# A change to a kernel

A Trainium2 kernel in Tile for eight cores. Each change is traced through the code before it is run; then its result is given, and at the end why.

## The reference

~~~python
import numpy as np
import jax
import jax.numpy as jnp
def _softmax(x, axis=-1):
    return jax.nn.softmax(x, axis=axis)
def _gelu(x):
    return jax.nn.gelu(x, approximate=True)
def _silu(x):
    return jax.nn.silu(x)
def _sigmoid(x):
    return jax.nn.sigmoid(x)
def _layernorm(x, axis=-1, eps=1e-05):
    m = jnp.mean(x, axis=axis, keepdims=True)
    v = jnp.var(x, axis=axis, keepdims=True)
    return (x - m) / jnp.sqrt(v + eps)
def _scatter_add(tgt, idx, src, axis=0):
    return tgt.at[idx].add(src)
def _segment_sum(src, seg, n):
    return jax.ops.segment_sum(src, seg, n)
kernel_name = 'mk_adaln_d1_jaxref_r8_7e6d00'
def setup_float32(seed: int=0):
    np.random.seed(seed)
    _w = jnp.asarray
    def _L0_attn_setup():
        import jax, jax.numpy as jnp
        import numpy as np
        B, S, D = (8, 256, 128)
        EPS = 1e-07
        def _loc_weights(steps):
            idx = jnp.arange(steps)
            location = jnp.abs(idx[None, :] - idx[:, None]).astype(jnp.float32)
            lw = 1.0 / (location + EPS) * (location != 0).astype(jnp.float32)
            return lw
        key = jax.random.key(0)
        kx, kw = jax.random.split(key)
        x = jax.random.normal(kx, (B, S, D), dtype=jnp.float32)
        limit = float(np.sqrt(6.0 / (D + D)))
        W = jax.random.uniform(kw, (D, D), dtype=jnp.float32, minval=-limit, maxval=limit)
        b = jnp.zeros((D,), dtype=jnp.float32)
        return {'x': x, 'W': W, 'b': b}
    _L0_attn_in = _L0_attn_setup()
    def _L0_ffn_setup():
        import jax, jax.numpy as jnp
        import numpy as np
        D_MODEL, D_FF, N_EXPERTS, TOP_K = (128, 512, 8, 2)
        BATCH, SEQ = (2, 256)
        key = jax.random.key(0)
        ks = jax.random.split(key, 10)
        s = 0.02
        return {'x': jax.random.normal(ks[0], (BATCH, SEQ, D_MODEL), jnp.float32), 'Wg': jax.random.normal(ks[1], (D_MODEL, N_EXPERTS), jnp.float32) * s, 'W1': jax.random.normal(ks[2], (N_EXPERTS, D_MODEL, D_FF), jnp.float32) * s, 'b1': jnp.zeros((N_EXPERTS, D_FF), jnp.float32), 'W2': jax.random.normal(ks[3], (N_EXPERTS, D_FF, D_MODEL), jnp.float32) * s, 'b2': jnp.zeros((N_EXPERTS, D_MODEL), jnp.float32), 'Ws1': jax.random.normal(ks[4], (D_MODEL, D_FF), jnp.float32) * s, 'bs1': jnp.zeros((D_FF,), jnp.float32), 'Ws2': jax.random.normal(ks[5], (D_FF, D_MODEL), jnp.float32) * s, 'bs2': jnp.zeros((D_MODEL,), jnp.float32)}
    _L0_ffn_in = _L0_ffn_setup()
    _L0_c = _w((lambda *s: np.random.randn(*s).astype(np.float32) * 0.05)(8, 128))
    _L0_wmod = _w((lambda *s: np.random.randn(*s).astype(np.float32) * 0.05)(128, 6 * 128) * 128 ** (-0.5))
    _d = {'L0_attn_x': _L0_attn_in['x'], 'L0_attn_W': _L0_attn_in['W'], 'L0_attn_b': _L0_attn_in['b'], 'L0_ffn_Wg': _L0_ffn_in['Wg'], 'L0_ffn_W1': _L0_ffn_in['W1'], 'L0_ffn_b1': _L0_ffn_in['b1'], 'L0_ffn_W2': _L0_ffn_in['W2'], 'L0_ffn_b2': _L0_ffn_in['b2'], 'L0_ffn_Ws1': _L0_ffn_in['Ws1'], 'L0_ffn_bs1': _L0_ffn_in['bs1'], 'L0_ffn_Ws2': _L0_ffn_in['Ws2'], 'L0_ffn_bs2': _L0_ffn_in['bs2'], 'L0_c': _L0_c, 'L0_wmod': _L0_wmod}
    _x0 = _d['L0_attn_x']
    _d['L0_attn_x'] = jax.random.normal(jax.random.fold_in(jax.random.key(0), 1), (8, 1024, 128), dtype=_x0.dtype)
    del _x0
    return _d
def reference_float32(L0_attn_x, L0_attn_W, L0_attn_b, L0_ffn_Wg, L0_ffn_W1, L0_ffn_b1, L0_ffn_W2, L0_ffn_b2, L0_ffn_Ws1, L0_ffn_bs1, L0_ffn_Ws2, L0_ffn_bs2, L0_c, L0_wmod):
    def _L0_attn_ref(x, W, b):
        import jax, jax.numpy as jnp
        import numpy as np
        B, S, D = (8, 256, 128)
        EPS = 1e-07
        def _loc_weights(steps):
            idx = jnp.arange(steps)
            location = jnp.abs(idx[None, :] - idx[:, None]).astype(jnp.float32)
            lw = 1.0 / (location + EPS) * (location != 0).astype(jnp.float32)
            return lw
        steps = x.shape[1]
        x_tran = jnp.matmul(x, W) + b
        weights = jnp.einsum('bsd,btd->bst', x_tran, x)
        lw = _loc_weights(steps)
        weights = jnp.exp(jnp.tanh(weights * lw))
        off_diag = 1.0 - jnp.eye(steps, dtype=weights.dtype)
        weights = weights * off_diag
        weights = weights / (jnp.sum(weights, axis=-1, keepdims=True) + EPS)
        return jnp.matmul(weights, x)
    def _L0_ffn_ref(x, Wg, W1, b1, W2, b2, Ws1, bs1, Ws2, bs2):
        import jax, jax.numpy as jnp
        import numpy as np
        D_MODEL, D_FF, N_EXPERTS, TOP_K = (128, 512, 8, 2)
        BATCH, SEQ = (2, 256)
        B, S, D = x.shape
        xf = x.reshape(B * S, D)
        T = B * S
        logits = xf @ Wg
        top_vals, top_idx = jax.lax.top_k(logits, TOP_K)
        top_w = jax.nn.softmax(top_vals, axis=-1)
        combine = jnp.zeros((T, N_EXPERTS), x.dtype).at[jnp.arange(T)[:, None], top_idx].add(top_w)
        h = jax.nn.relu(jnp.einsum('td,edf->tef', xf, W1) + b1)
        sparse = jnp.einsum('te,tef,efd->td', combine, h, W2)
        sparse = sparse + combine @ b2
        shared = jax.nn.relu(xf @ Ws1 + bs1) @ Ws2 + bs2
        out = sparse + shared
        return out.reshape(B, S, D)
    x = L0_attn_x
    mod = (_silu(L0_c) @ L0_wmod).reshape(L0_c.shape[0], 6, 1, -1)
    sa, ca, ga, sb, cb, gb = (mod[:, 0], mod[:, 1], mod[:, 2], mod[:, 3], mod[:, 4], mod[:, 5])
    ga = (2 * (ga >= 0) - 1) * jnp.maximum(jnp.abs(ga), 0.25)
    gb = (2 * (gb >= 0) - 1) * jnp.maximum(jnp.abs(gb), 0.25)
    h = _layernorm(x, axis=-1) * (1 + ca) + sa
    x = x + ga * _L0_attn_ref(h, L0_attn_W, L0_attn_b)
    h = _layernorm(x, axis=-1) * (1 + cb) + sb
    x = x + gb * _L0_ffn_ref(h, L0_ffn_Wg, L0_ffn_W1, L0_ffn_b1, L0_ffn_W2, L0_ffn_b2, L0_ffn_Ws1, L0_ffn_bs1, L0_ffn_Ws2, L0_ffn_bs2)
    return x
_drawn_inputs = setup_float32
def setup_float32(seed=0):
    import zlib
    import numpy as np
    out = dict(_drawn_inputs(seed))
    spreads = {'L0_attn_b': (0.0, 0.8),
     'L0_ffn_b1': (0.0, 0.8),
     'L0_ffn_b2': (0.0, 0.462),
     'L0_ffn_bs1': (0.0, 0.8),
     'L0_ffn_bs2': (0.0, 0.336)}
    factors = {'L0_attn_W': 8.0,
     'L0_ffn_Wg': 2.872,
     'L0_ffn_W1': 5.207,
     'L0_ffn_W2': 4.073,
     'L0_ffn_Ws1': 3.706,
     'L0_ffn_Ws2': 2.849}
    for name, (base, spread) in spreads.items():
        noise = np.random.default_rng([zlib.crc32(name.encode()), seed]).standard_normal(out[name].shape)
        drawn = base * np.exp(spread * noise) if base else spread * noise
        out[name] = jnp.asarray(drawn.astype(out[name].dtype))
    for name, factor in factors.items():
        out[name] = (out[name] * factor).astype(out[name].dtype)
    return out
def setup_inputs():
    return {k: jnp.asarray(v).astype(jnp.bfloat16) for k, v in setup_float32(0).items()}
def reference(**inputs):
    out = reference_float32(**{k: v.astype(jnp.float32) for k, v in inputs.items()})
    return jax.tree.map(lambda v: v.astype(jnp.bfloat16), out)
~~~

## The kernel

This version passes the check below.

~~~python
from contextlib import ExitStack
import ml_dtypes
import numpy as np
import concourse.bass as bass
from concourse import mybir
from concourse.libnrt import (
    PhysicalAddress,
    get_dma_mask_from_physical,
    logical_to_physical_core_id,
)
F32 = mybir.dt.float32
BF = mybir.dt.bfloat16
I32 = mybir.dt.int32
ALU = mybir.AluOpType
AF = mybir.ActivationFunctionType
ET = mybir.EngineType
EIGHT = ("core_a", "core_b", "hbm")
def input_shard_spec():
    return {"L0_attn_x": (EIGHT, None, None), "L0_c": (EIGHT, None)}
def kernel(tc, ins, outs):
    nc = tc.nc
    out = outs[0]
    x, W, b = ins["L0_attn_x"], ins["L0_attn_W"], ins["L0_attn_b"]
    Wg, W1, b1 = ins["L0_ffn_Wg"], ins["L0_ffn_W1"], ins["L0_ffn_b1"]
    W2, b2 = ins["L0_ffn_W2"], ins["L0_ffn_b2"]
    Ws1, bs1 = ins["L0_ffn_Ws1"], ins["L0_ffn_bs1"]
    Ws2, bs2 = ins["L0_ffn_Ws2"], ins["L0_ffn_bs2"]
    c, wmod = ins["L0_c"], ins["L0_wmod"]
    P = 128
    J = 8
    E = 8
    GROUPS = ((0, 2), (2, 2), (4, 2), (6, 2))
    SENDS = ((0, 2), (2, 2), (4, 2), (6, 2))
    NG = len(GROUPS)
    AB = (14.0, 4.0, 2.0, 2.0)
    V, G, A, T = nc.vector, nc.gpsimd, nc.scalar, nc.tensor
    with ExitStack() as st:
        cp = st.enter_context(tc.tile_pool(name="const", bufs=1))
        wk = st.enter_context(tc.tile_pool(name="work", bufs=2))
        dp = st.enter_context(tc.tile_pool(name="dram", bufs=2, space=bass.MemoryType.DRAM))
        ps = st.enter_context(tc.tile_pool(name="psum", bufs=2, space=bass.MemoryType.PSUM))
        A.preload_act_table(AF.Tanh)
        K = 2 * J - 1
        dist = np.abs(8 * (np.arange(P)[:, None, None] - np.arange(P)[None, None, :])
                      - (np.arange(K)[None, :, None] - 7)).astype(np.float32)
        table = np.zeros((P, K + 2, P), np.float32)
        table[:, 2:] = (np.float32(1) / (dist + np.float32(1e-7))) * (dist != 0)
        table[:, 0] = np.eye(P)
        table[:, 1] = -np.eye(P)
        cdram = nc.inline_tensor(table.astype(ml_dtypes.bfloat16), name="loc_table")
        cst = cp.tile([P, K + 2, P], BF, name="cst")
        ident, negI = cst[:, 0, :], cst[:, 1, :]
        xt = cp.tile([P, J, P], BF, name="xt")
        xv = x[0].rearrange("(p j) d -> p j d", j=J)
        ccol = cp.tile([P, 1], BF, name="ccol")
        wm = cp.tile([P, 768], BF, name="wm")
        Wsb = cp.tile([P, P], BF, name="Wsb")
        bcol = cp.tile([P, 1], BF, name="bcol")
        W1r = cp.tile([P, E + 1, 512], BF, name="W1r")
        W2r = cp.tile([P, E + 1, 4, P], BF, name="W2r")
        Wgr = cp.tile([P, E], BF, name="Wgr")
        b1r = cp.tile([P, E + 1, 512], BF, name="b1r")
        b2r = cp.tile([E + 1, P], BF, name="b2r")
        V.memset(b1r[:].rearrange("p e f -> p (e f)").bitcast(I32), 0)
        nc.sync.dma_start(out=xt[:, 0:4, :], in_=xv[:, 0:4, :])
        nc.scalar.dma_start(out=ccol[:], in_=c.rearrange("o d -> d o"), allow_slow_non_contiguous=True)
        nc.sync.dma_start(out=xt[:, 4:8, :], in_=xv[:, 4:8, :])
        nc.scalar.dma_start(out=wm[:], in_=wmod[:, :])
        nc.sync.dma_start(out=cst[:, 0:2, :], in_=cdram[:, 0:2, :])
        nc.scalar.dma_start(out=Wsb[:], in_=W[:, :])
        nc.sync.dma_start(out=cst[:, 2:11, :], in_=cdram[:, 2:11, :])
        nc.scalar.dma_start(out=bcol[:], in_=b.rearrange("(d o) -> d o", o=1), allow_slow_non_contiguous=True)
        nc.sync.dma_start(out=W1r[:, 0, :], in_=Ws1[:, :])
        nc.sync.dma_start(out=W1r[:, 1:5, :], in_=W1[0:4].rearrange("e d f -> d e f"))
        nc.sync.dma_start(out=b1r[P - 1:P, 1:, :], in_=b1.rearrange("(a e) f -> a e f", a=1))
        nc.sync.dma_start(out=b1r[P - 1:P, 0:1, :], in_=bs1.rearrange("(a b f) -> a b f", a=1, b=1))
        nc.sync.dma_start(out=W1r[:, 5:9, :], in_=W1[4:8].rearrange("e d f -> d e f"))
        nc.sync.dma_start(out=Wgr[:], in_=Wg[:, :])
        nc.sync.dma_start(out=cst[:, 11:, :], in_=cdram[:, 11:, :])
        nc.sync.dma_start(out=W2r[:, 0, :, :], in_=Ws2.rearrange("(k f) d -> f k d", f=P))
        nc.sync.dma_start(out=b2r[0:E, :], in_=b2[:, :])
        nc.sync.dma_start(out=b2r[E:E + 1, :], in_=bs2.rearrange("(a f) -> a f", a=1))
        for e in range(0, E, 4):
            nc.sync.dma_start(out=W2r[:, 1 + e:5 + e, :, :].rearrange("f e k d -> f (e k) d"),
                              in_=W2[e:e + 4].rearrange("e (k f) d -> f (e k) d", f=P))
        ones = cp.tile([P, P], F32, name="ones")
        zer = cp.tile([P, P], F32, name="zer")
        V.memset(ones[:], 1.0)
        V.memset(zer[:], 0.0)
        wz = cp.tile([P, 512], BF, name="wz")
        V.memset(wz[:], 0.0)
        mhalf = cp.tile([P, 4], F32, name="mhalf")
        V.memset(mhalf[:], -0.5)
        vt = cp.tile([P, J, P + 1], BF, name="vt")
        V.memset(vt[:, :, P:P + 1], 1.0)
        identf = cp.tile([P, P], F32, name="identf")
        G.affine_select(out=identf[:], in_=ones[:], pattern=[[-1, P]], compare_op=ALU.is_equal,
                        fill=0.0, base=0, channel_multiplier=1)
        M1 = cp.tile([P, P], F32, name="M1")
        G.affine_select(out=M1[:, 0:127], in_=zer[:, 0:127], pattern=[[0, 127]], compare_op=ALU.not_equal,
                        fill=-1.0, base=-127, channel_multiplier=1)
        G.memset(M1[:, 127:128], 0.0)
        G.tensor_tensor(out=M1[:, 0:127], in0=M1[:, 0:127], in1=identf[:, 0:127], op=ALU.add)
        M2 = cp.tile([P, P], F32, name="M2")
        G.tensor_scalar(out=M2[:], in0=identf[:], scalar1=-1.0 / P, scalar2=None, op0=ALU.add)
        iota8 = cp.tile([P, E], F32, name="iota8")
        G.iota(out=iota8[:], pattern=[[1, E]], base=0, channel_multiplier=0,
               allow_small_or_imprecise_dtypes=True)
        n2s, cms = [], []
        for i in range(3):
            n2 = cp.tile([P, 2, P], BF, name=f"n2_{i}")
            V.memset(n2[:, :, P - 1:P], 1.0)
            n2s.append(n2)
            cm = cp.tile([P, 2, E + 2], BF, name=f"cm_{i}")
            V.memset(cm[:], 2.0)
            cms.append(cm)
        def sb(shape, dt, name):
            return cp.tile(shape, dt, name=name)
        th, sl, lo = (sb([P, 1], F32, n) for n in ("th", "sl", "lo"))
        hiB, loB, gvB, AT = (sb([P, P], BF, n) for n in ("hiB", "loB", "gvB", "AT"))
        gbF = sb([P, P], F32, "gbF")
        AG, sbB, saB, sgn = (sb([P, P], F32, n) for n in ("AG", "sbB", "saB", "sgn"))
        gbias = sb([P, E], F32, "gbias")
        gsg, gmg = sb([P, P], F32, "gsg"), sb([P, P], F32, "gmg")
        mc = sb([P, 4], F32, "mc")
        sa_c, ca_c, sb_c, cb_c = (mc[:, i:i + 1] for i in range(4))
        mB, mag = sb([P, 512], F32, "mB"), sb([P, 256], F32, "mag")
        gaB, gbB = mB[:, 256:384], mB[:, 384:512]
        n1 = sb([P, J, P], BF, "n1")
        hT, xT = sb([P, J * P], BF, "hT"), sb([P, J * P], BF, "xT")
        xs, x2 = sb([P, J, P], F32, "xs"), sb([P, J, P], F32, "x2")
        bc32 = sb([P, 1], F32, "bc32")
        every = [sb([P, 8, n, P], BF, f"every{k}") for k, (_, n) in enumerate(SENDS)]
        mine = sb([P, J, P], BF, "mine")
        W1p = sb([P, E + 1, 512], BF, "W1p")
        Wgf, Wg32 = sb([P, E], F32, "Wgf"), sb([P, E], F32, "Wg32")
        sel = sb([E, E, P], BF, "sel")
        HB, YB = 5, 2
        def bank(shape, dt, name, tag="hid"):
            return ps.tile(shape, dt, name=name, tag=tag, bufs={"hid": HB, "y": YB, "av": 1}[tag])
        ops = {}
        def op(key, engs, deps, fn, take=None, give=None, rel=0.0, bonus=0.0):
            ops[key] = dict(engs=engs, deps=list(deps), fn=fn, take=take, give=give or [], rel=rel, bonus=bonus)
        def f_th(_):
            A.activation(out=th[:], in_=ccol[:], func=AF.Tanh, scale=0.5)
        def f_s2(_):
            V.scalar_tensor_tensor(out=sl[:], in0=th[:], scalar=1.0, in1=ccol[:], op0=ALU.add, op1=ALU.mult)
        def f_hl(_):
            A.activation(out=hiB[:], in_=ones[:], func=AF.Identity, scale=sl[:, 0:1])
            A.activation(out=lo[:], in_=hiB[:, 0:1], func=AF.Identity, scale=-1.0, bias=sl[:, 0:1])
            A.activation(out=loB[:], in_=ones[:], func=AF.Identity, scale=lo[:, 0:1])
        op("th", {"A": 0.1}, [], f_th, rel=11.5)
        op("s2", {"V": 0.07}, ["th"], f_s2, bonus=20.0)
        op("hl", {"A": 1.05}, ["s2"], f_hl)
        box = {}
        def f_mcp(_):
            mcp = box["mcp"] = bank([P, 8], F32, "mcp")
            for k, w in enumerate((hiB, loB)):
                for n, j in enumerate((0, 1, 3, 4)):
                    T.matmul(mcp[:, n:n + 1], lhsT=wm[:, j * P:(j + 1) * P], rhs=w[:, 0:1],
                             start=(k == 0 and n == 0), stop=(k == 1 and n == 3), skip_group_check=True)
        op("mcp", {"T": 0.3}, ["hl"], f_mcp, take="hid", rel=12.5)
        def f_mc(_):
            V.tensor_scalar(out=mc[:, 0:4:2], in0=box["mcp"][:, 0:4:2], scalar1=0.5, scalar2=None, op0=ALU.mult)
            V.tensor_scalar(out=mc[:, 1:4:2], in0=box["mcp"][:, 1:4:2], scalar1=0.5, scalar2=1.0, op0=ALU.mult,
                            op1=ALU.add)
            V.tensor_copy(out=bc32[:], in_=bcol[:])
        op("mc", {"V": 0.35}, ["mcp"], f_mc, give=["mcp"])
        def f_mbp(_):
            mbp = box["mbp"] = bank([P, 512], F32, "mbp")
            for n, w in enumerate((hiB, loB)):
                T.matmul(mbp[:, 0:384], lhsT=w[:], rhs=wm[:, 0:384], start=(n == 0), stop=False,
                         skip_group_check=True)
                T.matmul(mbp[:, 384:512], lhsT=w[:], rhs=wm[:, 640:768], start=False, stop=(n == 1),
                         skip_group_check=True)
        op("mbp", {"T": 0.55}, ["hl"], f_mbp, take="hid", rel=12.5)
        def f_mB(_):
            A.activation(out=mB[:], in_=box["mbp"][:], func=AF.Copy, scale=0.5)
            A.activation(out=mag[:], in_=box["mbp"][:, 256:512], func=AF.Abs, scale=0.5)
        op("mB", {"A": 0.76}, ["mbp"], f_mB, give=["mbp"])
        def f_ga(_):
            V.tensor_scalar(out=sgn[:], in0=gaB, scalar1=0.0, scalar2=2.0, op0=ALU.is_ge, op1=ALU.mult)
            V.tensor_scalar(out=mag[:, 0:P], in0=mag[:, 0:P], scalar1=0.25, scalar2=None, op0=ALU.max)
            V.scalar_tensor_tensor(out=gaB, in0=sgn[:], scalar=-1.0, in1=mag[:, 0:P], op0=ALU.add, op1=ALU.mult)
            V.scalar_tensor_tensor(out=gvB[:], in0=mB[:, 128:256], scalar=1.0, in1=gaB, op0=ALU.add, op1=ALU.mult)
        op("ga", {"V": 0.8}, ["mB"], f_ga)
        def f_gb(_):
            G.tensor_scalar(out=gsg[:], in0=gbB, scalar1=0.0, scalar2=2.0, op0=ALU.is_ge, op1=ALU.mult)
            G.tensor_scalar(out=gsg[:], in0=gsg[:], scalar1=-1.0, scalar2=None, op0=ALU.add)
            G.tensor_scalar(out=gmg[:], in0=mag[:, P:2 * P], scalar1=0.25, scalar2=None, op0=ALU.max)
            G.tensor_tensor(out=gbF[:], in0=gsg[:], in1=gmg[:], op=ALU.mult)
        op("gb", {"G": 2.2}, ["mB"], f_gb)
        def f_xs(js):
            def f(_):
                if js[0] == 0:
                    G.tensor_tensor(out=saB[:], in0=mB[:, 0:128], in1=gaB, op=ALU.mult)
                n = len(js)
                G.tensor_tensor(out=xs[:, js[0]:js[0] + n], in0=xt[:, js[0]:js[0] + n],
                                in1=saB[:].unsqueeze(1).to_broadcast([P, n, P]), op=ALU.add)
            return f
        for g, (j0, nj) in enumerate(GROUPS):
            op(f"xs{g}", {"G": 0.37 * nj + (0.4 if g == 0 else 0)}, ["ga"] if g == 0 else ["xs0"],
               f_xs(range(j0, j0 + nj)))
        def f_stats(name, src, n):
            def f(_):
                stt = wk.tile([P, n, 6], F32, name="stt", tag=f"stt{n}")
                mv = box[name, "mv"] = wk.tile([P, n, 2], F32, name="mv", tag=f"mv{n}")
                rs = box[name, "rs"] = wk.tile([P, n], F32, name="rs", tag=f"rs{n}")
                for i, t in enumerate(src):
                    V.bn_stats(out=stt[:, i, :], in_=t)
                for i in range(n):
                    V.bn_aggr(out=mv[:, i, :], in_=stt[:, i, :])
                V.tensor_scalar(out=rs[:], in0=mv[:, :, 1], scalar1=1e-5, scalar2=None, op0=ALU.add)
            return f
        def f_pow(name, n):
            def f(_):
                rs = box[name, "rs"]
                G.tensor_tensor(out=rs[:], in0=rs[:], in1=mhalf[:, 0:n], op=ALU.pow)
            return f
        for h in range(2):
            js = range(4 * h, 4 * h + 4)
            nm = f"ln{h}"
            op(f"bn{h}", {"V": 1.4}, [], f_stats(nm, [xt[:, j, :] for j in js], 4), rel=10.9 + 0.7 * h)
            op(f"pw{h}", {"G": 1.0}, [f"bn{h}"], f_pow(nm, 4))
            def f_nm(_, nm=nm):
                b = box[nm, "nm"] = wk.tile([P, 1], F32, name="nm", tag="nm")
                G.tensor_tensor(out=b[:], in0=box[nm, "mv"][:, 3, 0:1], in1=box[nm, "rs"][:, 3:4], op=ALU.mult)
                G.tensor_scalar(out=b[:], in0=b[:], scalar1=-1.0, scalar2=None, op0=ALU.mult)
            op(f"nm{h}", {"G": 0.3}, [f"pw{h}"], f_nm)
            for i, j in enumerate(js):
                def f_n1(eng, nm=nm, i=i, j=j):
                    if eng == "A":
                        A.activation(out=n1[:, j, :], in_=xt[:, j, :], func=AF.Identity, scale=box[nm, "rs"][:, i:i + 1],
                                     bias=box[nm, "nm"][:, 0:1])
                    else:
                        (V if eng == "V" else G).tensor_scalar(
                            out=n1[:, j, :], in0=xt[:, j, :], scalar1=box[nm, "mv"][:, i, 0:1],
                            scalar2=box[nm, "rs"][:, i:i + 1], op0=ALU.subtract, op1=ALU.mult)
                op(f"ln{h}.{i}", {"A": 0.39} if i == 3 else {"V": 0.22}, [f"nm{h}" if i == 3 else f"pw{h}"], f_n1)
            def f_tp(_, h=h):
                tp = box["tp", h] = bank([P, 4, P], BF, "tp")
                for i in range(4):
                    T.transpose(tp[:, i, :], n1[:, 4 * h + i, :], ident)
            op(f"tp{h}", {"T": 0.3}, [f"ln{h}.{i}" for i in range(4)], f_tp, take="hid", rel=13.0)
            def f_hT(_, h=h):
                A.activation(out=hT[:, 512 * h:512 * h + 512], in_=box["tp", h][:].rearrange("p a b -> p (a b)"),
                             func=AF.Identity, scale=ca_c, bias=sa_c)
            op(f"hT{h}", {"A": 0.66}, [f"tp{h}", "mc"], f_hT, give=[f"tp{h}"])
            def f_vt(eng, h=h):
                (V if eng == "V" else G).tensor_tensor(out=vt[:, 4 * h:4 * h + 4, 0:P], in0=n1[:, 4 * h:4 * h + 4, :],
                                in1=gvB[:].unsqueeze(1).to_broadcast([P, 4, P]), op=ALU.mult)
            op(f"vt{h}", {"V": 0.34, "G": 1.2}, [f"ln{h}.{i}" for i in range(4)] + ["ga"], f_vt)
        for n, (lo_, hi_) in enumerate(((0, 256), (256, 512), (512, 1024))):
            def f_xp(_, n=n, lo_=lo_, hi_=hi_):
                xp = box["xp", n] = bank([P, 512], F32, "xp")
                T.matmul(xp[:, 0:hi_ - lo_], lhsT=Wsb[:], rhs=hT[:, lo_:hi_], start=True, stop=True)
            def f_xT(eng, n=n, lo_=lo_, hi_=hi_):
                if eng == "A":
                    A.activation(out=xT[:, lo_:hi_], in_=box["xp", n][:, 0:hi_ - lo_], func=AF.Identity,
                                 bias=bc32[:, 0:1])
                else:
                    V.tensor_scalar(out=xT[:, lo_:hi_], in0=box["xp", n][:, 0:hi_ - lo_], scalar1=bc32[:, 0:1],
                                    scalar2=None, op0=ALU.add)
            w = (hi_ - lo_) / 1000
            op(f"xp{n}", {"T": w / 1.95}, [f"hT{lo_ // 512}"], f_xp, take="hid", rel=13.5)
            op(f"xT{n}", {"A": w / 1.2 + 0.15, "V": w / 0.96 + 0.15}, [f"xp{n}", "mc"], f_xT, give=[f"xp{n}"])
        ORDER = (0, 3, 1, 2, 6, 4, 5, 8, 7)
        WV = (0, 1, 6, 5)
        def f_AT(_):
            G.tensor_scalar(out=AT[:], in0=M1[:], scalar1=cb_c, scalar2=None, op0=ALU.mult)
            G.tensor_copy(out=AT[:, 127:128], in_=sb_c)
        op("AT", {"G": 0.8}, ["mc"], f_AT)
        def f_AG(_):
            G.tensor_copy(out=Wg32[:], in_=Wgr[:])
            G.tensor_scalar(out=AG[:], in0=M2[:], scalar1=cb_c, scalar2=None, op0=ALU.mult)
            G.tensor_scalar(out=sbB[:], in0=ones[:], scalar1=sb_c, scalar2=None, op0=ALU.mult)
        def f_gw(_):
            gwp = box["gwp"] = bank([P, 2, E], F32, "gwp")
            T.matmul(gwp[:, 0], lhsT=AG[:], rhs=Wg32[:], start=True, stop=True, skip_group_check=True)
            T.matmul(gwp[:, 1], lhsT=sbB[:], rhs=Wg32[:], start=True, stop=True, skip_group_check=True)
        def f_gwf(_):
            V.tensor_copy(out=Wgf[:], in_=box["gwp"][:, 0])
            V.tensor_copy(out=gbias[:], in_=box["gwp"][:, 1])
        op("AG", {"G": 1.6}, ["mc"], f_AG, rel=17.5, bonus=8.0)
        op("gw", {"T": 0.5}, ["AG"], f_gw, take="hid", bonus=8.0)
        op("gwf", {"V": 0.16}, ["gw"], f_gwf, give=["gw"], bonus=8.0)
        for n, e in enumerate(ORDER):
            def f_wp(_, e=e):
                wp = box["wp", e] = bank([P, 512], F32, "wp")
                T.matmul(wp[:], lhsT=AT[:], rhs=W1r[:, e, :], start=True, stop=True)
            rel = 15.5 if e < 5 else 17.5
            op(f"wp{e}", {"T": 0.28}, ["AT"], f_wp, take="hid", rel=rel)
            if e in WV:
                def f_wc(_, e=e):
                    V.tensor_tensor(out=W1p[:, e, :], in0=box["wp", e][:], in1=b1r[:, e, :], op=ALU.add)
                op(f"wc{e}", {"V": 0.6}, [f"wp{e}"], f_wc, give=[f"wp{e}"], rel=17.6)
            else:
                def f_wa(_, e=e):
                    A.copy(out=W1p[:, e, :], in_=box["wp", e][:])
                def f_wb(_, e=e):
                    G.tensor_tensor(out=W1p[96:P, e, :], in0=W1p[96:P, e, :], in1=b1r[96:P, e, :], op=ALU.add)
                op(f"wa{e}", {"A": 0.48}, [f"wp{e}"], f_wa, give=[f"wp{e}"])
                op(f"wc{e}", {"G": 1.1}, [f"wa{e}"], f_wb, rel=17.6)
        op("sel", {"G": 1.0}, [],
           lambda _: G.tensor_copy(out=sel[:], in_=identf[0:E, 0:E].unsqueeze(2).to_broadcast([E, E, P])), rel=14.0)
        PTs, avs, hAs, cTs, cBs, sps, zs = {}, {}, {}, {}, {}, {}, {}
        PB = [1] + [2] * (NG - 1)
        def a_s(g, p):
            j0, nj = GROUPS[g]
            ns, n = 4 // nj, nj * P
            if g not in PTs:
                PTs[g] = wk.tile([P, J, n], BF, name="PT", tag=f"PT{nj}", bufs=3)
            sp = sps[g, p] = bank([P, ns, n], F32, "sp")
            for i in range(ns):
                jt = ns * p + ns - 1 - i
                T.matmul(sp[:, i, :], lhsT=hT[:, jt * P:(jt + 1) * P], rhs=xT[:, j0 * P:j0 * P + n],
                         start=True, stop=True, skip_group_check=True)
        def a_z(g, p):
            j0, nj = GROUPS[g]
            ns, n = 4 // nj, nj * P
            p0 = p - p % PB[g]
            if (g, p0) not in zs:
                zs[g, p0] = wk.tile([P, PB[g] * ns, n], F32, name="z", tag=f"z{nj}{PB[g]}", bufs=3)
            z = zs[g, p0][:, (p - p0) * ns:(p - p0 + 1) * ns, :]
            k0 = j0 - (ns * p + ns - 1) + 7
            base = cst[:, k0 + 2:k0 + 3, :]
            lw = bass.AP(base.tensor, base.offset, [base.ap[0], (P, ns), (1, n)])
            V.tensor_tensor(out=z, in0=sps[g, p][:], in1=lw, op=ALU.mult)
        def a_t(g, p):
            A.activation(out=zs[g, p][:], in_=zs[g, p][:], func=AF.Tanh)
        def a_e(g, p):
            ns = 4 // GROUPS[g][1]
            A.activation(out=PTs[g][:, ns * p:ns * (p + PB[g]), :], in_=zs[g, p][:], func=AF.Exp)
        def a_v(g, ps_):
            j0, nj = GROUPS[g]
            ns = 4 // nj
            if ps_[0] == 0:
                avs[g] = bank([P, nj, P + 1], F32, "av", "av")
                for i in range(nj):
                    T.matmul(avs[g][:, i, :], lhsT=negI, rhs=vt[:, j0 + i, :], start=(i == 0), stop=False,
                             skip_group_check=True)
            for p in ps_:
                for s in range(ns * p, ns * p + ns):
                    jt = 2 * ns * p + ns - 1 - s
                    for i in range(nj):
                        T.matmul(avs[g][:, i, :], lhsT=PTs[g][:, s, i * P:(i + 1) * P], rhs=vt[:, jt, :], start=False,
                                 stop=(s == J - 1 and i == nj - 1), skip_group_check=True)
        def a_x(g):
            j0, nj = GROUPS[g]
            av = avs[g]
            rec = wk.tile([P, nj], F32, name="rec", tag=f"rec{nj}")
            V.tensor_scalar(out=rec[:], in0=av[:, :, P], scalar1=1e-7, scalar2=None, op0=ALU.add)
            V.reciprocal(out=rec[:], in_=rec[:])
            for i in range(nj):
                V.scalar_tensor_tensor(out=x2[:, j0 + i, :], in0=av[:, i, 0:P], scalar=rec[:, i:i + 1],
                                       in1=xs[:, j0 + i, :], op0=ALU.mult, op1=ALU.add)
        def mk(f, *a):
            return lambda _: f(*a)
        for g, (j0, nj) in enumerate(GROUPS):
            npc = 2 * nj
            ns = 4 // nj
            for p in range(npc):
                xk = [f"xT{n}" for n, (a, z) in enumerate(((0, 2), (2, 4), (4, 8))) if j0 < z and a < j0 + nj]
                op(f"s{g}.{p}", {"T": 0.27}, xk + [f"hT{(ns * p) // 4}"], mk(a_s, g, p), take="hid", bonus=AB[g])
                op(f"z{g}.{p}", {"V": 0.6}, [f"s{g}.{p}"], mk(a_z, g, p), give=[f"s{g}.{p}"],
                   rel=14.5 if j0 + nj <= 2 else 18.5, bonus=AB[g])
            for p in range(0, npc, PB[g]):
                w = 0.1 + 0.43 * PB[g]
                op(f"t{g}.{p}", {"A": w}, [f"z{g}.{p + i}" for i in range(PB[g])], mk(a_t, g, p), bonus=AB[g])
                op(f"e{g}.{p}", {"A": w}, [f"t{g}.{p}"], mk(a_e, g, p), bonus=AB[g])
            lastp = npc - PB[g]
            if lastp:
                op(f"v{g}", {"T": 0.27 * lastp + 0.08 * nj}, [f"e{g}.{p}" for p in range(0, lastp, PB[g])] + ["vt0", "vt1"],
                   mk(a_v, g, tuple(range(lastp))), take="av", bonus=AB[g])
            else:
                op(f"v{g}", {"T": 0.0}, ["vt0", "vt1"], lambda _: None, take="av", bonus=AB[g])
            op(f"w{g}", {"T": 0.27 * PB[g]}, [f"v{g}", f"e{g}.{lastp}"], mk(a_v, g, tuple(range(lastp, npc))), bonus=AB[g])
            op(f"x{g}", {"V": 0.6 if nj == 1 else 0.9}, [f"w{g}", f"xs{g}"], mk(a_x, g), give=[f"v{g}"], bonus=AB[g])
        def gate_ops(g):
            b = box
            j0, nj = GROUPS[g]
            js = range(j0, j0 + nj)
            nm = f"g{g}"
            n2, cm = n2s[g % 3][:, 0:nj], cms[g % 3][:, 0:nj]
            B = dict(bonus=AB[g])
            op(f"gs{g}", {"V": 0.25 + 0.27 * nj}, [f"x{g}"], f_stats(nm, [x2[:, j, :] for j in js], nj), **B)
            op(f"gq{g}", {"G": 0.35 + 0.16 * nj}, [f"gs{g}"], f_pow(nm, nj), **B)
            def f_n2(eng):
                for i, j in enumerate(js):
                    (V if eng == "V" else G).tensor_scalar(out=n2[:, i, 0:P - 1], in0=x2[:, j, 0:P - 1], scalar1=b[nm, "mv"][:, i, 0:1],
                                    scalar2=b[nm, "rs"][:, i:i + 1], op0=ALU.subtract, op1=ALU.mult)
            op(f"gn{g}", {"V": 0.26 * nj} if g == 0 else {"V": 0.26 * nj, "G": 0.76 * nj}, [f"gq{g}"], f_n2, **B)
            def f_ht(_):
                ht = b[nm, "ht"] = bank([P, nj, P], BF, "ht")
                for i in range(nj):
                    T.transpose(ht[:, i, :], n2[:, i, :], ident)
            op(f"ht{g}", {"T": 0.07 * nj}, [f"gn{g}"], f_ht, take="hid", **B)
            def f_hA(eng):
                hA = hAs[g] = wk.tile([P, nj * P], BF, name="hA", tag=f"hA{nj}", bufs=3)
                (A.copy if eng == "A" else V.tensor_copy)(out=hA[:], in_=b[nm, "ht"][:].rearrange("p a b -> p (a b)"))
            op(f"gh{g}", {"V": 0.07 + 0.133 * nj, "A": 0.06 + 0.107 * nj}, [f"ht{g}"], f_hA, give=[f"ht{g}"], **B)
            def f_gt(_):
                tp = b[nm, "tp"] = bank([P, nj, P], F32, "tpf")
                for i, j in enumerate(js):
                    T.transpose(tp[:, i, :], x2[:, j, :], identf[:])
            op(f"gt{g}", {"T": 0.15 * nj}, [f"x{g}"], f_gt, take="hid", **B)
            def f_nT(eng):
                nT = b[nm, "nT"] = wk.tile([P, nj, P], F32, name="nT", tag=f"nT{nj}")
                (A.copy if eng == "A" else V.tensor_copy)(out=nT[:], in_=b[nm, "tp"][:])
            op(f"gc{g}", {"A": 0.06 + 0.107 * nj, "V": 0.07 + 0.133 * nj}, [f"gt{g}"], f_nT, give=[f"gt{g}"], **B)
            def f_gp(_):
                gp = b[nm, "gp"] = bank([P, nj, E], F32, "gp")
                for i in range(nj):
                    T.matmul(gp[:, i, :], lhsT=b[nm, "nT"][:, i, :], rhs=Wgf[:], start=True, stop=True,
                             skip_group_check=True)
            op(f"gg{g}", {"T": 0.25 * nj}, [f"gc{g}", "gwf"], f_gp, take="hid", **B)
            def f_mx(_):
                gp = b[nm, "gp"]
                lg = wk.tile([P, nj, E], F32, name="lg", tag=f"lg{nj}")
                for i in range(nj):
                    V.scalar_tensor_tensor(out=lg[:, i, :], in0=gp[:, i, :], scalar=b[nm, "rs"][:, i:i + 1],
                                           in1=gbias[:], op0=ALU.mult, op1=ALU.add)
                mx = wk.tile([P, nj, 8], F32, name="mx", tag=f"mx{nj}")
                for i in range(nj):
                    V.max(out=mx[:, i, :], in_=lg[:, i, :])
                dv = b[nm, "dv"] = wk.tile([P, nj], F32, name="dv", tag=f"dv{nj}")
                V.tensor_tensor(out=dv[:], in0=mx[:, :, 0], in1=mx[:, :, 1], op=ALU.subtract)
                b[nm, "lg"], b[nm, "mx"] = lg, mx
            op(f"gm{g}", {"V": 0.4 + 0.17 * nj}, [f"gg{g}", f"gq{g}"], f_mx, give=[f"gg{g}"], **B)
            def f_th2(_):
                dv = b[nm, "dv"]
                A.activation(out=dv[:], in_=dv[:], func=AF.Tanh, scale=0.5)
            op(f"gd{g}", {"A": 0.12}, [f"gm{g}"], f_th2, **B)
            def f_ix(_):
                ix = b[nm, "ix"] = wk.tile([P, nj, 8], mybir.dt.uint32, name="ix", tag=f"ix{nj}")
                for i in range(nj):
                    V.max_index(out=ix[:, i, :], in_max=b[nm, "mx"][:, i, :], in_values=b[nm, "lg"][:, i, :])
            op(f"gi{g}", {"V": 0.1 + 0.08 * nj}, [f"gm{g}"], f_ix, **B)
            def f_oh(_):
                w, ix = V, b[nm, "ix"]
                c = [wk.tile([P, nj, E], F32, name=f"c{k}", tag=f"c{k}{nj}") for k in range(4)]
                for k in range(2):
                    w.tensor_tensor(out=c[k][:], in0=iota8[:].unsqueeze(1).to_broadcast([P, nj, E]),
                                    in1=ix[:, :, k:k + 1].to_broadcast([P, nj, E]), op=ALU.is_equal)
                w.tensor_tensor(out=c[2][:], in0=c[0][:], in1=c[1][:], op=ALU.subtract)
                w.tensor_tensor(out=c[3][:], in0=c[0][:], in1=c[1][:], op=ALU.add)
                b[nm, "c"] = c
            op(f"go{g}", {"V": 0.45}, [f"gi{g}"], f_oh, **B)
            def f_cm(_):
                c, dv = b[nm, "c"], b[nm, "dv"]
                for i in range(nj):
                    V.scalar_tensor_tensor(out=cm[:, i, 0:E], in0=c[2][:, i, :], scalar=dv[:, i:i + 1], in1=c[3][:, i, :],
                                           op0=ALU.mult, op1=ALU.add)
            op(f"gw{g}", {"V": 0.1 + 0.1 * nj}, [f"gd{g}", f"go{g}"], f_cm, **B)
            def f_ct(_):
                ctp = b[nm, "ctp"] = bank([E + 1, nj, P], BF, "ctp")
                for i in range(nj):
                    T.transpose(ctp[:, i, :], cm[:, i, 0:E + 1], ident)
            op(f"gx{g}", {"T": 0.07 * nj}, [f"gw{g}"], f_ct, take="hid", **B)
            def f_cT(eng):
                cT = cTs[g] = wk.tile([E + 1, nj, P], BF, name="cT", tag=f"cT{nj}", bufs=3)
                if eng == "A":
                    A.activation(out=cT[:], in_=b[nm, "ctp"][:], func=AF.Copy, scale=0.5)
                else:
                    V.tensor_scalar(out=cT[:], in0=b[nm, "ctp"][:], scalar1=0.5, scalar2=None, op0=ALU.mult)
            op(f"gy{g}", {"V": 0.07 + 0.135 * nj, "A": 0.06 + 0.107 * nj}, [f"gx{g}"], f_cT, give=[f"gx{g}"], **B)
            def f_cB(_):
                n = nj * P
                cd = dp.tile([E, n], BF, name="cd", tag=f"cd{nj}")
                cB = cBs[g] = wk.tile([P, E, n], BF, name="cB", tag=f"cB{nj}")
                nc.sync.dma_start(out=cd[:], in_=cTs[g][0:E].rearrange("e a b -> e (a b)"))
                nc.sync.dma_start(out=cB[:].rearrange("p e t -> p (e t)"),
                                  in_=cd[:].rearrange("(o e) t -> o (e t)", o=1).to_broadcast([P, E * n]))
            op(f"cB{g}", {"S": 6.2}, [f"gy{g}"], f_cB, **B)
        PEB = {0: 2}
        for g in range(NG):
            gate_ops(g)
        hcs, hds, ys = {}, {}, {}
        def f_cb(g, es):
            def f(_):
                nj = GROUPS[g][1]
                cb = box["cb", g, es] = bank([P, 4 // nj, nj * P], F32, "cb")
                for i, e in enumerate(es):
                    T.matmul(cb[:, i, :], lhsT=sel[:, e - 1, :], rhs=cTs[g][0:E].rearrange("e a b -> e (a b)"),
                             start=True, stop=True, skip_group_check=True)
            return f
        def f_hc(g, es):
            def f(eng):
                nj = GROUPS[g][1]
                n, m = nj * P, 4 // nj
                hc = wk.tile([P, m, n], BF, name="hc", tag=f"hc{nj}", bufs=8)
                w = V if eng == "V" else G
                if ("cb", g, es) in box:
                    w.tensor_tensor(out=hc[:], in0=hAs[g][:].unsqueeze(1).to_broadcast([P, m, n]),
                                    in1=box["cb", g, es][:], op=ALU.mult)
                for i, e in enumerate(es):
                    if ("cb", g, es) not in box:
                        w.tensor_tensor(out=hc[:, i, :], in0=hAs[g][:], in1=cBs[g][:, e - 1, :], op=ALU.mult)
                    hcs[g, e] = hc[:, i, :]
            return f
        def f_m1(g, u):
            def f(_):
                e, fs = UNITS[g][u]
                nj = GROUPS[g][1]
                hc = hAs[g][:] if e == 0 else hcs[g, e]
                hp = box["hp", g, u] = bank([P, len(fs), nj * P], F32, "hp")
                for i, k in enumerate(fs):
                    T.matmul(hp[:, i, :], lhsT=W1p[:, e, k * P:(k + 1) * P], rhs=hc, start=True, stop=True,
                             skip_group_check=True)
            return f
        def f_re(g, u):
            def f(eng):
                hp = box["hp", g, u]
                hd = hds[g, u] = wk.tile(list(hp.shape), BF, name="hd", tag=f"hd{GROUPS[g][1]}", bufs=12)
                if eng == "A":
                    A.activation(out=hd[:], in_=hp[:], func=AF.Relu)
                else:
                    V.tensor_scalar(out=hd[:], in0=hp[:], scalar1=0.0, scalar2=None, op0=ALU.max)
            return f
        def f_m2(g, u):
            def f(_):
                e, fs = UNITS[g][u]
                nj = GROUPS[g][1]
                if u == 0:
                    ys[g] = bank([P, nj, P], F32, "y", "y")
                y, hd = ys[g], hds[g, u]
                for i, k in enumerate(fs):
                    for a in range(nj):
                        T.matmul(y[:, a, :], lhsT=hd[:, i, a * P:(a + 1) * P], rhs=W2r[:, e, k, :],
                                 start=(u == 0 and i == 0 and a == 0), stop=False, skip_group_check=True)
                if u == len(UNITS[g]) - 1:
                    for a in range(nj):
                        T.matmul(y[:, a, :], lhsT=cTs[g][:, a, :], rhs=b2r[:], start=False, stop=(a == nj - 1),
                                 skip_group_check=True)
            return f
        def f_yg(g):
            def f(_):
                nj = GROUPS[g][1]
                t = box["yg", g] = wk.tile([P, nj, P], F32, name="yg", tag=f"yg{nj}")
                V.tensor_tensor(out=t[:], in0=ys[g][:], in1=gbF[:].unsqueeze(1).to_broadcast([P, nj, P]), op=ALU.mult)
            return f
        def f_out(g):
            def f(eng):
                j0, nj = GROUPS[g]
                (V if eng == "V" else G).tensor_tensor(out=mine[:, j0:j0 + nj, :], in0=box["yg", g][:],
                                                       in1=x2[:, j0:j0 + nj, :], op=ALU.add)
            return f
        UNITS = [[(e, tuple(range(k, k + 4 // nj))) for e in ORDER for k in range(0, 4, 4 // nj)] for _, nj in GROUPS]
        prev = None
        for g, (j0, nj) in enumerate(GROUPS):
            m = 4 // nj
            sets = [ORDER[i:i + m] for i in range(1, E + 1, m)]
            for n, es in enumerate(sets):
                k = f"{g}.{es[0]}"
                if n < PEB.get(g, 0):
                    op(f"cb{k}", {"T": 0.27}, [f"gy{g}", "sel"], f_cb(g, es), take="hid", bonus=AB[g])
                    op(f"hc{k}", {"V": 0.6}, [f"cb{k}", f"gh{g}"], f_hc(g, es), give=[f"cb{k}"], bonus=AB[g])
                else:
                    op(f"hc{k}", {"G": 1.24, "V": 0.45} if g == 0 else {"G": 1.24}, [f"cB{g}", f"gh{g}"], f_hc(g, es), bonus=AB[g])
            last = len(UNITS[g]) - 1
            for u, (e, fs) in enumerate(UNITS[g]):
                d = [f"wc{e}", f"gh{g}" if e == 0 else f"hc{g}.{[es for es in sets if e in es][0][0]}"]
                d2 = [f"r{g}.{u}"]
                if prev:
                    d.append("m" + prev)
                    d2.append("n" + prev)
                prev = f"{g}.{u}"
                op("m" + prev, {"T": 0.27}, d, f_m1(g, u), take="hid")
                op("r" + prev, {"A": 0.48, "V": 0.6}, ["m" + prev], f_re(g, u), give=["m" + prev])
                op("n" + prev, {"T": 0.27}, d2, f_m2(g, u), take="y" if u == 0 else None)
            op(f"y{g}", {"V": 0.07 + 0.135 * nj}, [f"n{g}.{last}", "gb"], f_yg(g), give=[f"n{g}.0"], bonus=4.0)
            op(f"o{g}", {"V": 0.07 + 0.135 * nj} if g == NG - 1 else {"G": 0.1 + 0.3 * nj}, [f"y{g}"], f_out(g))
        ov = out.rearrange("r (p j) d -> p r j d", j=J)
        def phys(node, r):
            return logical_to_physical_core_id(r, node, trn_type="TRN2")
        def send(cc, k):
            j0, nj = SENDS[k]
            own = mine[:, j0:j0 + nj, :]
            for arm in tc.SwitchCoreId([ET.Pool, ET.SP], n=256):
                r = arm.logical % 8
                node = arm.node_id_4
                first = arm.logical - r
                root = phys(node, first)
                if r == 0:
                    inc = sum(bin(get_dma_mask_from_physical(phys(node, first + s), root)).count("1")
                              for s in range(1, 8))
                    nc.sync.dma_start(out=ov[:, 0, j0:j0 + nj, :], in_=own)
                    if k == 0:
                        cc.wait_entry_barrier(synchronizes=[t[:] for t in every])
                    cc.wait_inc(cc.sems[k], inc, acquire=[every[k][:]])
                    nc.sync.dma_start(out=ov[:, 1:8, j0:j0 + nj, :].rearrange("p r j d -> p r (j d)"),
                                      in_=every[k][:, 1:8].rearrange("p r j d -> p r (j d)"))
                else:
                    pa = PhysicalAddress.from_phys(root, node_id=node)
                    cc.remote_dma(every[k][:, r].rearrange("p a b -> p (a b)"), own.rearrange("p a b -> p (a b)"),
                                  remote_sem=cc.sems[k], pid=pa.pnc, routing_id=pa.rid,
                                  dma_engine_mask=get_dma_mask_from_physical(arm.pa.phys, root))
        for k, (j0, nj) in enumerate(SENDS):
            op(f"send{k}", {"G": 1.0}, [f"o{g}" for g in range(NG) if j0 <= GROUPS[g][0] < j0 + nj],
               lambda _, k=k: send(cc, k))
        SCHEDULE = """
        bn0:V th:A s2:V bn1:V pw0:G hl:A nm0:G ln0.0:V *10 mbp:T pw1:G ln0.1:V ln0.3:A ln0.2:V mcp:T mB:A tp0:T mc:V
        nm1:G ln1.0:V AT:G ln1.1:V ln1.3:A ln1.2:V ga:V hT0:A *2 tp1:T sel:G wp3:T hT1:A vt0:V xp0:T xp1:T wp0:T xT0:V
        vt1:G xT1:A xp2:T wc0:V wa3:A s0.0:T s0.1:T xT2:A z0.0:V s0.2:T xs0:G s0.3:T z0.1:V s1.0:T t0.0:A s1.1:T z0.2:V
        wc3:G s1.2:T t0.1:A z1.0:V e0.0:A s1.3:T z1.1:V xs1:G t0.2:A wp2:T e0.1:A z0.3:V xs2:G wp1:T e0.2:A z1.2:V
        s2.0:T AG:G t0.3:A z1.3:V v0:T e0.3:A wc1:V t1.0:A s2.1:T z2.0:V xs3:G w0:T gw:T x0:V t1.2:A gb:G s2.2:T s2.3:T
        gwf:V gs0:V e1.0:A gt0:T gc0:V e1.2:A z2.1:V *1 v1:T gq0:G z2.2:V gg0:T wa2:A gn0:V w1:T t2.0:A wc2:G gm0:V
        ht0:T wp4:T gh0:A wp6:T gi0:V gd0:A m0.0:T wa4:A x1:V m0.1:T e2.0:A wp8:T wc4:G go0:V gs1:V wa8:A *1 v2:T r0.0:A
        gw0:V gt1:T gq1:G r0.1:A z2.3:V gx0:T n0.0:T gy0:A gc1:V wp5:T gn1:G t2.2:A wc6:V cb0.3:T cB0:S cb0.2:T hc0.3:V
        gg1:T e2.2:A n0.1:T hc0.2:V wc8:G ht1:T m0.2:T gm1:V gh1:A m0.3:T r0.2:A w2:T gi1:V gd1:A m0.4:T r0.3:A go1:V
        n0.2:T r0.4:A m0.5:T gw1:V wp7:T r0.5:A wc5:V m0.6:T gx1:T wa7:A n0.3:T gy1:V m0.7:T r0.6:A n0.4:T x2:V wc7:G
        m0.8:T r0.7:A n0.5:T m0.9:T r0.8:A s3.0:T gt2:T r0.9:A cB1:S hc0.4:V hc0.8:G s3.1:T gc2:A n0.6:T z3.0:V s3.2:T
        m0.10:T z3.1:V n0.7:T r0.10:A m0.11:T s3.3:T z3.2:V t3.0:A gg2:T z3.3:V n0.8:T m0.12:T r0.11:V e3.0:A n0.9:T
        m0.13:T r0.12:V n0.10:T m0.14:T t3.2:A n0.11:T r0.13:V m0.15:T n0.12:T r0.14:V m0.16:T e3.2:A v3:T r0.15:V
        n0.13:T r0.16:V m0.17:T hc1.3:G w3:T r0.17:A gs2:V n0.14:T m1.0:T x3:V n0.15:T gq2:G r1.0:A m1.1:T n0.16:T
        r1.1:A hc1.2:G m1.2:T gm2:V n0.17:T r1.2:A m1.3:T n1.0:T gi2:V m1.4:T gd2:A gn2:G r1.3:A n1.1:T go2:V m1.5:T
        r1.4:A n1.2:T gw2:V m1.6:T r1.5:A gs3:V gx2:T n1.3:T gy2:A m1.7:T r1.6:V n1.4:T gq3:G cB2:S r1.7:A m1.8:T y0:V
        n1.5:T r1.8:A hc1.4:G m1.9:T gn3:V n1.6:T r1.9:A gt3:T n1.7:T gc3:A ht2:T hc1.8:G n1.8:T gh2:A m1.10:T ht3:T
        m1.11:T r1.10:A gh3:V gg3:T o0:G r1.11:V m1.12:T n1.9:T gm3:V r1.12:A m1.13:T send0:G n1.10:T r1.13:A m1.14:T
        gi3:V n1.11:T gd3:A go3:V r1.14:A m1.15:T n1.12:T r1.15:A gw3:V m1.16:T n1.13:T r1.16:A m1.17:T n1.14:T hc2.3:G
        r1.17:A gx3:T m2.0:T gy3:V n1.15:T r2.0:A m2.1:T cB3:S n1.16:T hc2.2:G r2.1:A m2.2:T n1.17:T r2.2:A m2.3:T y1:V
        n2.0:T r2.3:A hc2.4:G m2.4:T n2.1:T r2.4:A m2.5:T n2.2:T r2.5:A m2.6:T hc2.8:G n2.3:T r2.6:A m2.7:T n2.4:T
        r2.7:A m2.8:T n2.5:T o1:G r2.8:A m2.9:T n2.6:T r2.9:A send1:G m2.10:T n2.7:T r2.10:A m2.11:T n2.8:T r2.11:A
        m2.12:T n2.9:T r2.12:A m2.13:T hc3.3:G n2.10:T r2.13:A m2.14:T n2.11:T r2.14:A m2.15:T n2.12:T hc3.2:G r2.15:A
        m2.16:T n2.13:T r2.16:A m2.17:T n2.14:T hc3.4:G r2.17:A m3.0:T n2.15:T r3.0:A m3.1:T n2.16:T r3.1:A m3.2:T
        hc3.8:G n2.17:T r3.2:A m3.3:T y2:V n3.0:T r3.3:A m3.4:T o2:G n3.1:T r3.4:A m3.5:T n3.2:T r3.5:A send2:G m3.6:T
        n3.3:T r3.6:A m3.7:T n3.4:T r3.7:A m3.8:T n3.5:T r3.8:A m3.9:T n3.6:T r3.9:A m3.10:T n3.7:T r3.10:A m3.11:T
        n3.8:T r3.11:A m3.12:T n3.9:T r3.12:A m3.13:T n3.10:T r3.13:A m3.14:T n3.11:T r3.14:A m3.15:T n3.12:T r3.15:A
        m3.16:T n3.13:T r3.16:A m3.17:T n3.14:T r3.17:A n3.15:T n3.16:T n3.17:T y3:V o3:V send3:G
        """
        with tc.collective(replica_groups=[list(range(8))], shared_outs=[t[:] for t in every], sems=len(SENDS)) as cc:
            wbank = bank([P, 512], F32, "warm", "y")
            todo = set(ops)
            with tc.manual_schedule(engines={ET.PE, ET.Activation, ET.DVE, ET.Pool}):
                for word in SCHEDULE.split():
                    if word[0] == "*":
                        for _ in range(int(word[1:])):
                            T.matmul(wbank[:], lhsT=wz[:, 0:P], rhs=wz[:], start=True, stop=True)
                        continue
                    key, eng = word.split(":")
                    todo.remove(key)
                    ops[key]["fn"](eng)
            assert not todo, todo
~~~

## The check

Each version is built for the chip and then run in the instruction-level simulator with its race detector on. The run must end, and the outputs must be finite and agree with the reference within bounds. A version can fail by a data race, a semaphore race, a deadlock, NaN or inf, wrong values, a read of memory that it has not written, or a refusal by the build. The simulator fills memory that was never written with NaN and refuses most reads of bytes that still belong to an earlier tile. Tile gives a tile its slot at its first write; tiles of one tag take their slots in the order in which the code first writes them, while other ready work may be reordered; a deadlock over slots is found when the kernel is built.

## Change 1, to the kernel above

~~~diff
--- before.py
+++ after.py
@@ -61,7 +61,15 @@
         Wgr = cp.tile([P, E], BF, name="Wgr")
         b1r = cp.tile([P, E + 1, 512], BF, name="b1r")
         b2r = cp.tile([E + 1, P], BF, name="b2r")
-        V.memset(b1r[:].rearrange("p e f -> p (e f)").bitcast(I32), 0)
+        bz = b1r[:].rearrange("p e f -> p (e f)").bitcast(I32)
+        ones = cp.tile([P, P], F32, name="ones")
+        zer = cp.tile([P, P], F32, name="zer")
+        V.memset(ones[:], 1.0)
+        V.memset(zer[:], 0.0)
+        wz = cp.tile([P, 512], BF, name="wz")
+        V.memset(wz[:], 0.0)
+        G.memset(bz[:, 0:1536], 0)
+        V.memset(bz[:, 1536:], 0)
         nc.sync.dma_start(out=xt[:, 0:4, :], in_=xv[:, 0:4, :])
         nc.scalar.dma_start(out=ccol[:], in_=c.rearrange("o d -> d o"), allow_slow_non_contiguous=True)
         nc.sync.dma_start(out=xt[:, 4:8, :], in_=xv[:, 4:8, :])
@@ -83,12 +91,6 @@
         for e in range(0, E, 4):
             nc.sync.dma_start(out=W2r[:, 1 + e:5 + e, :, :].rearrange("f e k d -> f (e k) d"),
                               in_=W2[e:e + 4].rearrange("e (k f) d -> f (e k) d", f=P))
-        ones = cp.tile([P, P], F32, name="ones")
-        zer = cp.tile([P, P], F32, name="zer")
-        V.memset(ones[:], 1.0)
-        V.memset(zer[:], 0.0)
-        wz = cp.tile([P, 512], BF, name="wz")
-        V.memset(wz[:], 0.0)
         mhalf = cp.tile([P, 4], F32, name="mhalf")
         V.memset(mhalf[:], -0.5)
         vt = cp.tile([P, J, P + 1], BF, name="vt")
@@ -573,6 +575,7 @@
         ov = out.rearrange("r (p j) d -> p r j d", j=J)
         def phys(node, r):
             return logical_to_physical_core_id(r, node, trn_type="TRN2")
+        RECV = ((), (0,), (1, 2), (3,))
         def send(cc, k):
             j0, nj = SENDS[k]
             own = mine[:, j0:j0 + nj, :]
@@ -585,11 +588,13 @@
                     inc = sum(bin(get_dma_mask_from_physical(phys(node, first + s), root)).count("1")
                               for s in range(1, 8))
                     nc.sync.dma_start(out=ov[:, 0, j0:j0 + nj, :], in_=own)
-                    if k == 0:
-                        cc.wait_entry_barrier(synchronizes=[t[:] for t in every])
-                    cc.wait_inc(cc.sems[k], inc, acquire=[every[k][:]])
-                    nc.sync.dma_start(out=ov[:, 1:8, j0:j0 + nj, :].rearrange("p r j d -> p r (j d)"),
-                                      in_=every[k][:, 1:8].rearrange("p r j d -> p r (j d)"))
+                    for i in RECV[k]:
+                        i0, ni = SENDS[i]
+                        if i == 0:
+                            cc.wait_entry_barrier(synchronizes=[t[:] for t in every])
+                        cc.wait_inc(cc.sems[i], inc, acquire=[every[i][:]])
+                        nc.sync.dma_start(out=ov[:, 1:8, i0:i0 + ni, :].rearrange("p r j d -> p r (j d)"),
+                                          in_=every[i][:, 1:8].rearrange("p r j d -> p r (j d)"))
                 else:
                     pa = PhysicalAddress.from_phys(root, node_id=node)
                     cc.remote_dma(every[k][:, r].rearrange("p a b -> p (a b)"), own.rearrange("p a b -> p (a b)"),
~~~

### Trace

**1. The diff, hunk by hunk.**
- Hunk 1: `bz` names an I32 view of `b1r`. `ones`, `zer` and `wz` are allocated and memset earlier. The single V memset of `b1r` becomes `G.memset(bz[:, 0:1536], 0)` and `V.memset(bz[:, 1536:], 0)`.
- Hunk 2: the old allocations and memsets of `ones`, `zer` and `wz` are removed.
- Hunk 3: adds `RECV = ((), (0,), (1, 2), (3,))`.
- Hunk 4: in the root's arm of `send`, the entry barrier, the `wait_inc` on `cc.sems[i]` and the DMA from `every[i]` to `ov[:, 1:8]` now run for each `i in RECV[k]`, not for `k` itself. The sender's arm is unchanged.

**2. Does the split memset cover `b1r`?** `b1r` is `[128, 9, 512]` bf16, so flat 4608 elements, or 9216 bytes per partition. As I32 that is 2304 columns. G writes 0..1535 and V writes 1536..2303, with no gap and no overlap. One I32 column holds two bf16 elements, so 1536 columns are 3072 elements, exactly experts slots 0..5. V has slots 6..8. The seam falls at byte 6144, a multiple of 4. Both are SBUF writes starting at partition 0, and GpSimd may write SBUF. An integer zero pattern is bf16 zero. The slice is taken from a view, as the code also does with `n2s[g % 3][:, 0:nj]` followed by `n2[:, i, :]`. Coverage is complete.

**3. Are the bias DMAs ordered after both halves?** `b1r[P - 1:P, 1:, :]` covers slots 1..8 of partition 127 and so overlaps G's half (slots 1..5) and V's half (6..8). `b1r[P - 1:P, 0:1, :]` covers slot 0, G's half only. Both DMAs come later in code than both memsets and between them overlap both halves, so Tile records write-after-write dependencies on two engines and emits both waits. Neither is left to queue order. The readers are `f_wc` for e in (0, 1, 6, 5), on V, over all 128 partitions, and `f_wb` on G, over partitions 96..127. They read zeros from the memsets and row 127 from the DMAs, all earlier writers of the same tile. For e = 5 the V reader takes slot 5, cleared by G, which is again a tracked cross-engine dependency. For e = 6 the clear is V's own.

**4. Can the sync queue stall into a cycle?** The SP queue holds `xt`, `cst`, `W1r` and then the `b1r` DMAs. The latter now wait also for G's memset. That memset is G's first instruction in the printed code and has no inputs, so it waits for nothing from SP. G's next instruction, `affine_select` on `ones`, waits for V's first memset, which also has no inputs. No cycle results.

**5. Do G and V interfere in their two memsets?** The Trainium skill's SBUF page says the two share one read and write port pair, and that a clash is an exclusive lock where the loser blocks. That costs time, not data.

**6. Are the moved tiles still written before use?** `ones` is first read by `identf`'s `affine_select`, `zer` by `M1`'s, and `wz` by the warm-up matmuls at `*10`. The memsets now precede all of these by more than before. Each name is allocated once, in `cp`, with its own tag and the same shape. The sum of space is unchanged. No second `tile()` call remains after hunk 2.

**7. The receive loop, k by k.** `SENDS` has four entries.
- k=0: `RECV[0]` is empty. The root stores `ov[:, 0, 0:2, :]` from `own`; it touches no `every` and no `cc` call.
- k=1: root stores its own 2:4. Then i=0: `i0, ni = 0, 2`, barrier, `wait_inc(cc.sems[0], inc)`, store `ov[:, 1:8, 0:2]` from `every[0][:, 1:8]`.
- k=2: own 4:6. i=1: sems[1], store 2:4. i=2: sems[2], store 4:6.
- k=3: own 6:8. i=3: sems[3], store 6:8.

Indices 0, 1, 2, 3 occur once each, so every column of rows 1..7 is written once and row 0 once per k. Shapes per partition: seven ranks, `(j d)` = 256 on both sides. All of `out` is produced.

**8. Does each wait have the right count and semaphore?** Senders with r = 1..7 still signal `remote_sem=cc.sems[k]` with the mask of `get_dma_mask_from_physical(arm.pa.phys, root)`. `inc` sums the bit counts for the same seven cores and does not depend on k, so it holds for sems[i]. Each semaphore has one batch of increments and one wait. In k=2 two waits follow each other, on different semaphores, so neither can be met by the other's increments. Each `acquire` names the buffer `every[i]` that is read next. No semaphore is reused, and a count arriving early merely stays.

**9. Does the later barrier break anything?** Could a remote write to `every[0]` land on the root before its `wait_entry_barrier`? The sender's arm calls no barrier itself, and nothing printed orders a sender's `send0` after the root's wait, before or after the change. So protection of the buffer must come from `tc.collective(..., shared_outs=...)`, whose lines are not printed. On the root nothing touches `every` before i=0: the first local access is the store in k=1, after the barrier and the acquire. The barrier still precedes every `wait_inc`. The barrier's inner signalling cannot be read here.

**10. Could the cores wait on each other in a ring?** Suppose the senders' first `remote_dma` needs a signal that the root gives only at the barrier. The root reaches `send1` after `o1`, which comes from `y1`, `n1.17` and local work; none of these scheduled ops needs another core. The barrier then runs, the senders proceed through `send0`, and sems[0] rises. Suppose instead that the barrier needs the senders to have entered: they enter the collective without waiting for the root's stores. In `send2` the root waits for sems[1] and sems[2]; senders raise these from their own `send1` and `send2`, which wait for nothing that the root does after its barrier. Chain ends in local work, so no cycle. On the root's Pool, `hc2.3` to `hc2.8` now run before the first wait, and `hc3.3` onwards after `send1`; this moves only time.

**11. Does a read of `mine` race a later write?** `send0` reads `mine[:, 0:2]`, and `o1` writes 2:4, disjoint; `o3` on V writes 6:8 before `send3` reads them. Each store depends on its `o` through the tile. The late reads of `every[0]` meet no reuse: four distinct tiles, `every0` to `every3`, with one remote writing each.

**12. Weighing.** No fault was found. The riskiest new access is the root's read of `every[0]` in `send1`, two stages after the senders may have filled it; it is closed by `cc.wait_inc(cc.sems[i], inc, acquire=[every[i][:]])` behind the barrier at i == 0. The remaining doubt is the builder's unseen rules on where the barrier may stand and on a root arm without any `cc` call. The forecast is a pass.

Verdict before the run: it passes the check (chance of passing: 87 in 100).

### Result

The version passed the check.

## Why change 1 passed

A near version gave wrong values:

~~~text
AssertionError: relative error 1.122104e-01 > 2e-2
assert 0.11221040753957735 < 0.02
~~~

From that version to this one:

~~~diff
--- before.py
+++ after.py
@@ -63,5 +63,12 @@
         b2r = cp.tile([E + 1, P], BF, name="b2r")
         bz = b1r[:].rearrange("p e f -> p (e f)").bitcast(I32)
-        G.memset(bz[:, 0:1280], 0)
+        ones = cp.tile([P, P], F32, name="ones")
+        zer = cp.tile([P, P], F32, name="zer")
+        V.memset(ones[:], 1.0)
+        V.memset(zer[:], 0.0)
+        wz = cp.tile([P, 512], BF, name="wz")
+        V.memset(wz[:], 0.0)
+        G.memset(bz[:, 0:1536], 0)
+        V.memset(bz[:, 1536:], 0)
         nc.sync.dma_start(out=xt[:, 0:4, :], in_=xv[:, 0:4, :])
         nc.scalar.dma_start(out=ccol[:], in_=c.rearrange("o d -> d o"), allow_slow_non_contiguous=True)
@@ -85,15 +92,8 @@
             nc.sync.dma_start(out=W2r[:, 1 + e:5 + e, :, :].rearrange("f e k d -> f (e k) d"),
                               in_=W2[e:e + 4].rearrange("e (k f) d -> f (e k) d", f=P))
-        ones = cp.tile([P, P], F32, name="ones")
-        zer = cp.tile([P, P], F32, name="zer")
-        V.memset(ones[:], 1.0)
-        V.memset(zer[:], 0.0)
-        wz = cp.tile([P, 512], BF, name="wz")
-        V.memset(wz[:], 0.0)
         mhalf = cp.tile([P, 4], F32, name="mhalf")
         V.memset(mhalf[:], -0.5)
         vt = cp.tile([P, J, P + 1], BF, name="vt")
         V.memset(vt[:, :, P:P + 1], 1.0)
-        V.memset(bz[:, 1280:], 0)
         identf = cp.tile([P, P], F32, name="identf")
         G.affine_select(out=identf[:], in_=ones[:], pattern=[[-1, P]], compare_op=ALU.is_equal,
~~~

The easiest break is the order of the clears against the bias loads into the same tile. Row 127 of `b1r` carries the biases, written by `in_=b1.rearrange("(a e) f -> a e f", a=1)` and its `bs1` partner. In this version `G.memset(bz[:, 0:1536], 0)` and `V.memset(bz[:, 1536:], 0)` both stand before those DMAs, and Tile orders overlapping writes as the code writes them, so the loads land last.

The near version cleared only `bz[:, 0:1280]` early and put `V.memset(bz[:, 1280:], 0)` after the DMAs. 1280 I32 columns are 2560 bf16 elements, five slots of 512. The late clear therefore zeroed slots 5 to 8 on all partitions, row 127 included: the `b1` rows of experts 4 to 7. Every access was ordered and finite, so only the values suffered; the message's `1.122104e-01 > 2e-2` fits, though it names no tensor. The `RECV` lines do not differ between the two, so they are not the cause.

The deciding rule, that a later write in the code wins, comes from the code and Tile's write-after-write tracking. On the receiving side, `acquire=[every[i][:]]` makes each later store from `every[i]` wait for its count.

On a chip. No chip run of this version is shown, and a pass in the simulator leaves that open.

The trace in hindsight. The forecast was right. Step 3 decided it: it placed both memsets before both bias DMAs.

Step 10 is false in "the root waits for sems[1] and sems[2]": by default `wait_inc` executes nothing and holds no engine; the later stores reading `every[1]` and `every[2]` wait. Its finding of no cycle stands.

Step 11 is false in "one remote writing each": each buffer receives seven slices, one for each r from 1 to 7. They are disjoint.

Step 12 is false in "two stages after": the read of `every[0]` moved from `send0` to `send1`, one stage.

The pass settles, for the simulator, the doubts on the barrier's place and on a root arm without a `cc` call. Steps 9 and 12 rested on builder lines not printed.

To carry over. When a clear of a tile is split or moved, check for each part that it still stands in the code before every DMA that fills bytes inside it, converting the view's columns to the loaded slots.
